# A change to a kernel

A Trainium2 kernel in raw Bass. Each change is traced through the code before it is run; then its result is given, and at the end why.

## The inputs

From the reference program:

~~~python
kernel_name = 'mk_decoder_preln_d1_seqx_r4_d495e4'
~~~

The reference program's inputs, by name, type and shape:

~~~text
x: float32 [2, 1024, 256]
ctx_1024: float32 [2, 154, 256]
fside_Bx16xSxS2_0: float32 [2, 16, 1024, 154]
mask_Bx16xSxS2_bk1: bool [2, 16, 1024, 154]
L0_attn_w_qkv: float32 [256, 768]
L0_attn_w_out: float32 [512, 256]
L0_attn_alpha: float32 [16]
L0_attn_beta: float32 [16]
L0_xattn_Wq: float32 [256, 1024]
L0_xattn_bq: float32 [1024]
L0_xattn_Wk: float32 [256, 1024]
L0_xattn_bk: float32 [1024]
L0_xattn_Wv: float32 [256, 1024]
L0_xattn_bv: float32 [1024]
L0_xattn_Wo: float32 [1024, 256]
L0_xattn_bo: float32 [256]
L0_ffn_gate_w: float32 [8, 256]
L0_ffn_gate_b: float32 [8]
L0_ffn_w1: float32 [8, 256, 352]
L0_ffn_b1: float32 [8, 352]
L0_ffn_w3: float32 [8, 256, 352]
L0_ffn_b3: float32 [8, 352]
L0_ffn_w2: float32 [8, 352, 256]
L0_ffn_b2: float32 [8, 256]
L0_ffn_sw1: float32 [256, 352]
L0_ffn_sb1: float32 [352]
L0_ffn_sw3: float32 [256, 352]
L0_ffn_sb3: float32 [352]
L0_ffn_sw2: float32 [352, 256]
L0_ffn_sb2: float32 [256]
~~~

## The kernel

This version passes the check below. Parts that the changes do not touch are left out, as marked.

~~~python
from collections import namedtuple
from contextlib import ExitStack
import numpy as np
import concourse.bass as bass
from concourse import mybir
ALU = mybir.AluOpType
ACT = mybir.ActivationFunctionType
AX = mybir.AxisListType
F32 = mybir.dt.float32
U8 = mybir.dt.uint8
I32 = mybir.dt.int32
U32 = mybir.dt.uint32
# ... lines 13 to 18 left out
NCH = 4
CT = 512
# ... lines 21 to 38 left out
        self.sem = sem
# ... lines 40 to 49 left out
        self.sem = sem
# ... lines 51 to 58 left out
    def wait_ge(self, sem, n):
        if n > self.past.get(id(sem), 0):
            self.engine.wait_ge(sem, n)
            self.past[id(sem)] = n
# ... lines 63 to 90 left out
NORMS = [(1, 0), (1, 1), (1, 2), (1, 3), (2, 0), (2, 1), (2, 2), (3, 0), (2, 3), (3, 1), (3, 2), (3, 3)]
SLOT = {kc: i % 3 for i, kc in enumerate(NORMS)}
BETWEEN = {2: (2, 2), 3: (3, 0), 4: (2, 3), 5: (3, 1), 7: (3, 2)}
FILL = {3: (0, 0), 4: (0, 1), 5: (1, 0), 6: (1, 1)}
# ... lines 95 to 113 left out
def decoder(nc, A, xs, zs, out):
    with ExitStack() as ctx:
# ... lines 116 to 121 left out
        pb = ctx.enter_context(nc.psum_tensor("pb", [P, 8, 512], F32))
        full = [sem(f"full{i}") for i in range(8)]
        free = [sem(f"free{i}") for i in range(8)]
        bank = Banks()
# ... lines 126 to 130 left out
        xnT = sb("xnT", [P, 3, 2, CT])
# ... lines 132 to 243 left out
        to_xs = sem("to_xs")
# ... lines 245 to 250 left out
        stat = signal("stat", [(kc, i, n) for kc in NORMS for i in range(4) for n in range(2)])
        rooted = signal("rooted", [(kc, n) for kc in NORMS for n in range(4)])
        normed = signal("normed", NORMS)
# ... lines 254 to 273 left out
        second = signal("second", range(NCH))
# ... lines 275 to 285 left out
        def spent(kc):
            k, c = kc
# ... lines 288 to 290 left out
        def _(e):
            w = Waits(e)
            def turned(k, c):
                for h in range(2):
                    u = bank.take(("xnT", k, c, h))
# ... lines 296 to 300 left out
                    b2 = NORMS.index((k, c)) % 2
# ... lines 302 to 304 left out
            def await_xnT(k, c):
                for h in range(2):
                    u = bank["xnT", k, c, h]
# ... lines 308 to 336 left out
            def project(c, name, blk, col):
                r = SLOT[1, c]
# ... lines 339 to 342 left out
                for k in range(2):
                    ins = e.matmul(pb[:, u.i, :], wqkv[:, k, col * P:(col + 1) * P], xnT[:, r, k, :],
# ... lines 345 to 373 left out
            def mixed(c, between=None):
                w.wait_ge(in_wout, 16)
                for h in range(2):
                    if h and between is not None:
# ... lines 378 to 388 left out
            def queries(u8, js=range(8)):
                c = u8 // 2
                r, cols = SLOT[2, c], slice(u8 % 2 * 256, u8 % 2 * 256 + 256)
                await_xnT(2, c)
                w.wait_ge(in_wq, 16)
                for j in js:
                    u = bank.take(("q", u8, j))
                    w.wait_ge(free[u.e], u.empty)
                    for k in range(2):
                        ins = e.matmul(pb[:, u.i, 0:256], wq[:, k, j * P:(j + 1) * P], xnT[:, r, k, cols],
# ... lines 399 to 418 left out
            def gate(c):
                r = SLOT[3, c]
                u = bank.take(("gate", c))
                await_xnT(3, c)
                w.wait_ge(in_sm, 224)
                w.wait_ge(free[u.e], u.empty)
                for k in range(2):
                    for i in range(4):
                        ins = e.matmul(pb[32 * i:32 * i + 32, u.i, 0:P], gw[:, k, :], xnT[:, r, k, i * P:(i + 1) * P],
                                       start=(k == 0), stop=(k == 1))
                ins.then_inc(full[u.i], 1)
            def gate_turned(c):
                u = bank.take(("gateT", c))
                d = bank["gate", c]
# ... lines 433 to 440 left out
                    lo = P * (8 * hf + n) if n < 8 else 2048 + P * (2 * hf + n - 8)
                    for q in range(2):
                        w.wait_ge(scaled.sem, scaled[2 * u8 + q, hf])
                        ins = e.transpose(pb[:, u.i, (2 * i + q) * P:(2 * i + q + 1) * P], wts[q][:, lo:lo + P],
                                          ident[:, :])
                ins.then_inc(full[u.i], 1)
            def product(u8, hf):
                b = u8 // 4
                uses = [u for g in range(2) for u in bank.take_pair(("av", u8, hf, g))]
                def turned_in(n):
                    d = bank["pT", u8, hf, n // 2]
                    w.wait_ge(free[d.i], d.drained)
                    return pT[:, hf, n, :]
                for n in range(8):
                    u, to = uses[n // 2], 64 * (n % 2 ^ n // 4)
                    w.wait_ge(free[u.e], u.empty)
                    e.matmul(pb[to:to + 64, u.i, 0:256], vm[b][:, 8 * hf + n, :], turned_in(n), start=True, stop=False)
                for g in range(2):
                    for r in (0, 2, 1, 3):
                        u, to = uses[2 * g + r // 2], 64 * (r % 2 ^ g)
                        ins = e.matmul(pb[to:to + 64, u.i, 0:256], vr[b][32 * r:32 * r + 32, 2 * hf + g, :],
                                       turned_in(8 + g)[32 * r:32 * r + 32, :], start=False, stop=True)
                        if r % 2:
                            ins.then_inc(full[u.i], 1)
            def values(u8, between, amid=None):
                for n in range(3):
                    d = bank["con", B - 1, n]
                    w.wait_ge(free[d.i], d.drained)
                for k in range(5):
# ... lines 470 to 478 stand in the diff
                    turned(*between)
                product(u8, 1)
            def combined(u8):
                w.wait_ge(in_wo, 32)
                for q in range(2):
                    u = bank.take(("wo", u8, q))
                    w.wait_ge(free[u.e], u.empty)
                    for j in range(8):
                        d = bank["av", u8, j // 4, j // 2 % 2, 0]
                        w.wait_ge(free[d.i], d.drained)
                        ins = e.matmul(pb[:, u.i, 0:D], oT[:, j, q * P:(q + 1) * P], wo[:, j, :],
                                       start=(j == 0), stop=(j == 7))
                    ins.then_inc(full[u.i], 1)
            def combined_by_halves(u8):
                tiles = [bank.take(("wo", u8, q)) for q in range(2)]
                for hf in range(2):
                    for q, u in enumerate(tiles):
                        w.wait_ge(free[u.e], u.empty)
                        for j in range(4 * hf, 4 * hf + 4):
                            d = bank["av", u8, hf, j // 2 % 2, 0]
                            w.wait_ge(free[d.i], d.drained)
                            ins = e.matmul(pb[:, u.i, 0:D], oT[:, j, q * P:(q + 1) * P], wo[:, j, :],
                                           start=(j == 0), stop=(j == 7))
                        if hf:
                            ins.then_inc(full[u.i], 1)
            def place(c):
                u = bank.take(("place", c))
                gt2 = gt[:, :, :].rearrange("p t n -> p (t n)")
                w.wait_ge(zeroed.sem, zeroed["ones"])
# ... lines 508 to 511 left out
            def shared_mm(c, half, third=None, amid=None):
                r, cols = SLOT[3, c], slice(half * 256, half * 256 + 256)
                await_xnT(3, c)
                w.wait_ge(in_sm, 224)
                for m, (lo, mw) in enumerate(MT):
                    u = bank.take(("sm", c, half, m))
                    w.wait_ge(free[u.e], u.empty)
                    for q, wm in enumerate((sw1, sw3)):
                        for k in range(2):
                            ins = e.matmul(pb[0:mw, u.i, q * 256:q * 256 + 256], wm[:, k, lo:lo + mw],
                                           xnT[:, r, k, cols], start=(k == 0), stop=(k == 1))
# ... lines 523 to 525 left out
            def shared_out(c, half, amid=None):
                for i in range(2):
                    u = bank.take(("so", c, half, i))
                    w.wait_ge(free[u.e], u.empty)
                    for m, (lo, mw) in enumerate(MT):
                        w.wait_ge(hZs.sem, hZs[c, half, m])
                        ins = e.matmul(pb[:, u.i, 0:D], hZof[2 * c + half][0:mw, m, i * P:(i + 1) * P],
                                       sw2[0:mw, m, :], start=(m == 0), stop=(m == 2))
                    ins.then_inc(full[u.i], 1)
                    if i == 0 and amid is not None:
                        amid()
# ... lines 537 to 542 left out
            for c in range(3):
                densum(c)
                project(c + 1, "k", 0, 2)
                if c == 0:
                    keys(7, 8)
                divided(c)
                scan_rest(c + 1)
                mixed(c, NORMS[c + 2] if c == 2 else None)
                if c < 2:
                    turned(*NORMS[c + 2])
                for b in CONTENTS[c]:
                    contents(b)
            queries(0, range(0, 4))
            densum(3)
            queries(0, range(4, 6))
            divided(3)
            queries(0, range(6, 8))
            scores(0)
            queries(1)
            mixed(3)
            turned(2, 1)
            for u8 in range(1, NU):
                gating = (u8 - 3) // 2 if u8 >= 3 and u8 % 2 else None
                scores(u8)
                if u8 < 7:
                    queries(u8 + 1)
                else:
                    shared_out(*FILL[6])
                values(u8 - 1, BETWEEN.get(u8), (lambda: place(u8 // 2 - 2)) if u8 in (4, 6) else None)
                if u8 - 1 in FILL and u8 < 7:
                    shared_out(*FILL[u8 - 1])
                if gating is not None:
# ... lines 575 to 581 stand in the diff
            combined_by_halves(7)
            shared_out(2, 0)
            shared_out(2, 1, lambda: turned(3, 3))
            gate(3)
# ... lines 586 to 592 stand in the diff
                w_reg[s] = e.value_load(sei[0:1, 0, s:s + 1], min_val=0, max_val=NE - 1)
            def rows_turned(s):
                u = bank.take(("xsT", s))
                w.wait_ge(in_row[s % NR], 16 * (s // NR + 1))
                w.wait_ge(free[u.e], u.empty)
                for k in range(2):
                    ins = e.transpose(pb[:, u.i, k * P:(k + 1) * P], xsl[:, s % NR, k * P:(k + 1) * P], ident[:, :])
                ins.then_inc(full[u.i], 1)
            def hidden(s):
                d = bank["xsT", s]
                w.wait_ge(free[d.i], d.drained)
                w.wait_ge(in_ew, 304)
                for q in range(2):
                    u = bank.take(("hid", s, q))
                    w.wait_ge(free[u.e], u.empty)
                    for k in range(2):
                        ins = e.matmul(pb[:, u.i, 0:F], xsT[:, s % 2, k, :],
                                       ew13[:, bass.ds(w_reg[s] * 1408 + q * 704 + k * F, F)],
                                       start=(k == 0), stop=(k == 1))
                    ins.then_inc(full[u.i], 1)
            def hidden_turned(s):
                u = bank.take(("hT", s))
                w.wait_ge(hsilu.sem, hsilu[s])
                w.wait_ge(free[u.e], u.empty)
                for m, (lo, mw) in enumerate(MT):
                    ins = e.transpose(pb[0:mw, u.i, m * P:(m + 1) * P], sZ[:, s % 2, lo:lo + mw], ident[:, :])
                ins.then_inc(full[u.i], 1)
            def results(s):
                u = bank.take(("y", s))
                d = bank["hT", s]
                w.wait_ge(free[d.i], d.drained)
                w.wait_ge(in_ew2, 256)
                w.wait_ge(free[u.e], u.empty)
                for m, (lo, mw) in enumerate(MT):
                    ins = e.matmul(pb[:, u.i, 0:D], sT[0:mw, s % 2, m, :],
# ... lines 628 to 633 stand in the diff
                if s == 0:
                    expert(0)
                if s < NS:
                    hidden(s)
                if s + 1 < NS:
                    expert(s + 1)
                if s == 0:
                    shared_out(3, 1)
                if 1 <= s <= NS:
                    hidden_turned(s - 1)
                if s >= 2:
                    results(s - 2)
        @block.scalar
        def _(e):
            w = Waits(e)
            def turned(k, c):
                r = SLOT[k, c]
                n = NORMS.index((k, c))
# ... lines 652 to 658 stand in the diff
            def normalise(k, c):
                n = NORMS.index((k, c))
                if n >= 2:
                    d = bank[("xnT", *NORMS[n - 2], 1)]
                    w.wait_ge(full[d.i], d.filled)
                    w.wait_ge(to_xs, 128 * sum(kc[0] == 3 for kc in NORMS[:n - 1]))
                w.wait_ge(rooted.sem, rooted[(k, c), 3])
                for i in range(2 if (k, c) in SPLIT else 4):
                    ins = e.activation(xn[:, n % 2, i, 0:D], x[:, 4 * c + i, :], ACT.Identity,
                                       bias=nm[:, n % 2, i:i + 1], scale=rs[:, n % 2, i:i + 1])
                ins.then_inc(*normed.next((k, c)))
            def keys(lo, hi):
                w.wait_ge(in_bqk, 16)
                for j in range(lo, hi):
                    u = bank["key", j]
                    w.wait_ge(full[u.i], u.filled)
                    e.activation(kT[:, :, j, :], pb[:, u.i, 0:PW].rearrange("p (b k) -> p b k", b=B), ACT.Identity,
                                 bias=bqk[:, 1, j:j + 1]).then_inc(free[u.i], 1)
            def contents(b):
                for n in range(2):
                    u = bank["con", b, n]
                    w.wait_ge(full[u.i], u.filled)
                    e.copy(vm[b][:, 8 * n:8 * n + 8, :], pb[:, u.i, :].rearrange("p (h n) -> p h n", h=8)
                           ).then_inc(free[u.i], 1)
                u = bank["con", b, 2]
                w.wait_ge(full[u.i], u.filled)
                e.copy(vr[b], pb[:, u.i, 0:256].rearrange("p (g n) -> p g n", g=4)).then_inc(free[u.i], 1)
            def scan(c, kinds):
                for name, blk in kinds:
# ... lines 688 to 728 left out
            def gate(c):
                d = bank["gateT", c]
                w.wait_ge(free[d.i], d.drained)
                e.activation(lg[:, :, :], lg[:, :, :], ACT.Exp).then_inc(*gatexp.next(c))
# ... lines 733 to 765 left out
            for c in range(3):
# ... lines 767 to 770 left out
                normalise(*NORMS[c + 2])
                scan(c + 1, PHI[2:4])
                turned(*NORMS[c + 2])
# ... lines 774 to 783 left out
            for u8 in range(1, NU):
                t0, t1 = 2 * u8, 2 * u8 + 1
                gating = u8 >= 3 and u8 % 2
# ... lines 787 to 790 left out
                if u8 in BETWEEN:
                    normalise(*BETWEEN[u8])
                if u8 not in BETWEEN:
                    exps(t0, range(0, 2))
                evacuate(u8 - 1, 1, 3, 5)
                if u8 in BETWEEN:
                    turned(*BETWEEN[u8])
                exps(t0, range(0 if u8 in BETWEEN else 2, 16))
                exps(t1, range(0, 2))
                if gating:
                    gate((u8 - 3) // 2)
                exps(t1, range(2, 8))
                if u8 in FILL:
                    shared_first(*FILL[u8])
                exps(t1, range(8, 16))
                if u8 in FILL:
                    shared_silu(*FILL[u8])
# ... lines 808 to 813 left out
            gate(3)
# ... lines 815 to 852 left out
        def _(e):
            w = Waits(e)
            def stats(k, c, lo=0, hi=4):
                n = NORMS.index((k, c))
                if k == 1:
                    w.wait_ge(in_x[c], 32 if c == 0 else 16)
                else:
                    d = bank[("mix", c, (hi - 1) // 2) if k == 2 else ("wo", 2 * c + (hi - 1) // 2, (hi - 1) % 2)]
                    w.wait_ge(free[d.i], d.drained)
                if n >= 2:
                    w.wait_ge(rooted.sem, rooted[NORMS[n - 2], 3])
                for i in range(lo, hi):
                    t = 4 * c + i
                    e.bn_stats(st[:, i, :], x[:, t, :]).then_inc(*stat.next(((k, c), i, 0)))
                    w.wait_ge(stat.sem, stat[(k, c), i, 0])
                    e.bn_aggr(mv[:, n % 2, i, :], st[:, i, :]).then_inc(*stat.next(((k, c), i, 1)))
            def normalise(k, c):
                n = NORMS.index((k, c))
                if n >= 2:
                    d = bank[("xnT", *NORMS[n - 2], 1)]
                    w.wait_ge(full[d.i], d.filled)
                    w.wait_ge(to_xs, 128 * sum(kc[0] == 3 for kc in NORMS[:n - 1]))
# ... lines 875 to 1001 left out
                w.wait_ge(raised.sem, raised[t])
                e.reciprocal(mx[:, t % 4, 3, :], mx[:, t % 4, 2, :]).then_inc(*summed.next(t))
            def product(u8, hf):
                w.wait_ge(in_bv, 16)
                if u8:
                    d = bank["wo", u8 - 1, 1]
                    w.wait_ge(full[d.i], d.filled)
                for i in range(2):
                    u, v = bank["av", u8, hf, i, 0], bank["av", u8, hf, i, 1]
                    w.wait_ge(full[u.i], u.filled)
                    w.wait_ge(full[v.i], v.filled)
                    j = 4 * hf + 2 * i
                    e.tensor_tensor(oT[:, j:j + 2, :], pb[:, u.i:u.i + 2, 0:256],
                                    bvT[:, j:j + 2].rearrange("p (j a) -> p j a", a=1).broadcast_to([P, 2, 256]),
                                    ALU.add).then_inc(free[u.i], 1)
            def attended(u8, qs=(0, 1)):
                w.wait_ge(xbo.sem, xbo[u8])
                for q in qs:
                    u = bank["wo", u8, q]
                    t = 2 * u8 + q
                    w.wait_ge(full[u.i], u.filled)
                    e.tensor_tensor(x[:, t, :], pb[:, u.i, 0:D], x[:, t, :], ALU.add).then_inc(free[u.i], 1)
            def step(op, *args, **kw):
                w.wait_ge(chain.sem, chain.count)
                op(*args, **kw).then_inc(*chain.next())
            def logits(c):
                u = bank["gate", c]
                w.wait_ge(full[u.i], u.filled)
                e.tensor_copy(gl[:, :], pb[:, u.i, 0:P]).then_inc(free[u.i], 1)
            def gate(c, amid=None):
# ... lines 1032 to 1038 stand in the diff
                w.wait_ge(chain.sem, chain.count)
                e.tensor_tensor(lg[:, :, :], lg4, per_token(gm[:, :]), ALU.subtract).then_inc(free[u.i], 1)
                w.wait_ge(gatexp.sem, gatexp[c])
                step(e.tensor_reduce, gm[:, :], lg[:, :, :], AX.X, ALU.add)
# ... lines 1043 to 1048 stand in the diff
                    step(e.tensor_tensor, gt[:, :, :], ga[:, :, :], per_token(gm[:, :]), ALU.is_ge)
                    step(e.tensor_tensor, gt[:, :, :], gt[:, :, :], per_expert(iot[:, :]), ALU.mult)
                    step(e.tensor_reduce, gm[:, :], gt[:, :, :], AX.X, ALU.max)
                    step(e.tensor_tensor, o, per_expert(iot[:, :]), per_token(gm[:, :]), ALU.is_equal)
                    step(e.tensor_tensor, gt[:, :, :], o, lg[:, :, :], ALU.mult)
                    step(e.tensor_reduce, wsel[:, i, :], gt[:, :, :], AX.X, ALU.add)
                    if i == 0:
                        step(e.scalar_tensor_tensor, out=ga[:, :, :], in0=o, scalar=-BIG, in1=ga[:, :, :],
                             op0=ALU.mult, op1=ALU.add)
                        if amid is not None:
                            amid()
                step(e.tensor_copy, xn[:, NORMS.index((3, c)) % 2, :, D + 1], wsel[:, 0, :])
                w.wait_ge(chain.sem, chain.count)
                e.tensor_tensor(gt[:, :, :], o1[:, 4 * c:4 * c + 4, :], o2[:, 4 * c:4 * c + 4, :], ALU.add
                                ).then_inc(*gated.next(c))
            def place(c):
                u = bank["place", c]
                w.wait_ge(zeroed.sem, zeroed["cnt"])
                step(e.tensor_copy, cnt[:, 0, :], cnt[:, 4, :])
                w.wait_ge(full[u.i], u.filled)
                for i in range(4):
                    step(e.tensor_tensor, cnt[:, i + 1, :], pb[:, u.i, 32 + NE * i:32 + NE * i + NE], cnt[:, i, :],
                         ALU.add)
                p4 = pb[:, u.i, 0:32].rearrange("p (t n) -> p t n", t=4)
                w.wait_ge(chain.sem, chain.count)
                e.tensor_tensor(ga[:, :, :], p4, cnt[:, 0:4, :], ALU.add).then_inc(free[u.i], 1)
                w.wait_ge(free[u.i], u.drained)
                step(e.tensor_tensor, ga[:, :, :], ga[:, :, :], per_expert(eoff[:, :]), ALU.add)
                for i, ox in enumerate((o1, o2)):
                    step(e.tensor_tensor, gt[:, :, :], ga[:, :, :], ox[:, 4 * c:4 * c + 4, :], ALU.mult)
# ... lines 1079 to 1088 left out
            def shared_act(c, half):
                n = 2 * c + half
                if n:
                    await_hZ(n)
                for m, (lo, mw) in enumerate(MT):
                    u = bank["sm", c, half, m]
                    w.wait_ge(hAs.sem, hAs[c, half, m])
                    e.scalar_tensor_tensor(out=hZof[n][0:mw, m, :], in0=pb[0:mw, u.i, 256:512],
                                           scalar=b13[0:mw, 1, m:m + 1], in1=hA[m][0:mw, :], op0=ALU.add, op1=ALU.mult
                                           ).then_inc(free[u.i], 1)
            def shared_held(c, half):
                n = 2 * c + half
                await_hZ(n)
                for m, (lo, mw) in enumerate(MT):
                    u = bank["sm", c, half, m]
                    d = bank["sm", (n - 1) // 2, (n - 1) % 2, m]
                    w.wait_ge(free[d.i], d.drained)
                    w.wait_ge(full[u.i], u.filled)
                    e.tensor_scalar(hA[m][0:mw, :], pb[0:mw, u.i, 0:256], b13[0:mw, 0, m:m + 1], None, ALU.add
                                    ).then_inc(*hBs.next((half, m)))
                    w.wait_ge(hBs.sem, hBs[half, m])
                    e.scalar_tensor_tensor(out=hZof[n][0:mw, m, :], in0=pb[0:mw, u.i, 256:512],
                                           scalar=b13[0:mw, 1, m:m + 1], in1=hA[m][0:mw, :], op0=ALU.add, op1=ALU.mult
                                           ).then_inc(free[u.i], 1)
            def shared_out(c, half):
                w.wait_ge(xsb.sem, xsb[c])
                for i in range(2):
                    t = 4 * c + 2 * half + i
                    u = bank["so", c, half, i]
                    w.wait_ge(full[u.i], u.filled)
# ... lines 1119 to 1124 stand in the diff
            for c in range(NCH):
                scan(c)
                for blk in range(2):
                    phi_of(c, "q", blk)
                if c:
                    mixed(c - 1)
                products(c, 0)
                if c < 2:
                    stats(1, c + 2)
                else:
                    stats(2, c - 2)
                densum(c)
                products(c, 1)
                divided(c)
            scores(0)
            scores(1)
            for t in range(2):
                for hs in heads_of(t):
                    mask(t, hs)
                    top(t, hs)
            total(0)
            mixed(3)
            def amid_gate():
                total(15)
                attended(6)
                shared_held(2, 1)
# ... lines 1151 to 1168 stand in the diff
                mask(t0, (0, H))
                top(t0, (0, H))
                if u8 == 7:
                    product(6, 0)
                mask(t1, (0, H))
                if u8 < 7:
                    product(u8 - 1, 0)
                if u8 in (4, 6):
                    place(u8 // 2 - 2)
                top(t1, (0, H))
                product(u8 - 1, 1)
                if gating is not None:
                    logits(gating)
                if u8 == 7:
                    shared_held(2, 0)
                total(t0)
# ... lines 1185 to 1197 stand in the diff
            n_e = cnt[:, 4, :]
            step(e.tensor_copy, nti[:, :], n_e)
            step(e.tensor_single_scalar, nti[:, :], nti[:, :], 7, ALU.logical_shift_right)
            step(e.tensor_copy, ntf[:, :], nti[:, :])
            step(e.tensor_tensor_scan, end[:, :], ones[:, 0:NE], ntf[:, :], 0.0, ALU.mult, ALU.add)
            step(e.tensor_scalar, jump[:, :], ntf[:, :], -1.0, float(RG // P), ALU.mult, ALU.add)
            step(e.tensor_tensor, cmpA, by_slot(slot[:, 0:NA], NA), by_end(end[:, :], NA), ALU.is_ge)
            step(e.tensor_reduce, seA[:, 0, :], cmpA, AX.X, ALU.add)
            step(e.tensor_tensor, cmpA, cmpA, by_end(jump[:, :], NA), ALU.mult)
# ... lines 1207 to 1213 stand in the diff
            shared_out(2, 0)
            step(e.tensor_scalar, end[:, :], end[:, :], float(NA), None, ALU.min)
            step(e.tensor_copy, early[:, 0:1], end[:, 0:1])
            step(e.tensor_tensor, early[:, 1:NE], end[:, 1:NE], end[:, 0:NE - 1], ALU.subtract)
            step(e.tensor_tensor, ntf2[:, 0:NA - 1], seA[:, 0, 1:NA], seA[:, 0, 0:NA - 1], ALU.is_gt)
            step(e.scalar_tensor_tensor, out=need[:, 1:NA], in0=ntf2[:, 0:NA - 1], scalar=16.0, in1=pace[:, 0:NA - 1],
                 op0=ALU.mult, op1=ALU.add)
            w.wait_ge(chain.sem, chain.count)
            e.tensor_copy(sei[:, :, 0:NA], seA).then_inc(*slots.next("early"))
            normalise(3, 3)
            shared_out(2, 1)
            logits(3)
            gate(3, lambda: shared_act(3, 0))
            shared_act(3, 1)
            place(3)
            step(e.tensor_tensor, ntf[:, :], n_e, eoff[:, :], ALU.add)
            w.wait_ge(chain.sem, chain.count)
            e.tensor_copy(prow[:, :], ntf[:, :]).then_inc(*prows.next(0))
            shared_out(3, 0)
            def late_ends():
                w.wait_ge(prows.sem, prows[0])
                step(e.scalar_tensor_tensor, out=ntf[:, :], in0=early[:, :], scalar=-float(P), in1=n_e,
                     op0=ALU.mult, op1=ALU.add)
                step(e.tensor_scalar, ntf[:, :], ntf[:, :], 127.0, None, ALU.add)
                step(e.tensor_copy, nti[:, :], ntf[:, :])
                step(e.tensor_single_scalar, nti[:, :], nti[:, :], 7, ALU.logical_shift_right)
                step(e.tensor_copy, ntf[:, :], nti[:, :])
                step(e.tensor_tensor_scan, end[:, :], ones[:, 0:NE], ntf[:, :], 0.0, ALU.mult, ALU.add)
            def late_jumps():
# ... lines 1243 to 1289 left out
            for s in range(NS + 2):
                if s < NS:
                    hidden(s)
                if s == 0:
                    shared_out(3, 1)
# ... lines 1295 to 1303 left out
        def _(e):
            w = Waits(e)
            def add_bo(u8):
                w.wait_ge(in_wo, 32)
                for h in range(2):
                    d = bank["xnT", 2, u8 // 2, h]
# ... lines 1310 to 1313 left out
            def rooting(k, c):
                n = NORMS.index((k, c))
                if n >= 2:
                    w.wait_ge(normed.sem, normed[NORMS[n - 2]])
                w.wait_ge(in_id, 32)
                w.wait_ge(stat.sem, stat[(k, c), 3, 1])
                mean, var = mv[:, n % 2, :, 0], mv[:, n % 2, :, 1]
                sd_, rs_, nm_ = sd[:, n % 2, :], rs[:, n % 2, :], nm[:, n % 2, :]
                e.tensor_tensor(sd_, var, cst[:, 0:1].broadcast_to([P, 4]), ALU.add).then_inc(*rooted.next(((k, c), 0)))
                e.tensor_tensor(nm_, mean, cst[:, 2:3].broadcast_to([P, 4]), ALU.mult).then_inc(*rooted.next(((k, c), 1)))
                w.wait_ge(rooted.sem, rooted[(k, c), 0])
                e.tensor_tensor(rs_, sd_, cst[:, 1:2].broadcast_to([P, 4]), ALU.pow).then_inc(*rooted.next(((k, c), 2)))
                w.wait_ge(rooted.sem, rooted[(k, c), 2])
                e.tensor_tensor(nm_, nm_, rs_, ALU.mult).then_inc(*rooted.next(((k, c), 3)))
            def scale(t):
                a4 = t % 4
                w.wait_ge(summed.sem, summed[t])
                w.wait_ge(zeroed.sem, zeroed[f"pad{t % 2}"])
                if t >= 2:
                    d = bank["pT", t // 2 - 1, 1, 4]
                    w.wait_ge(full[d.i], d.filled)
                main = wts[t % 2][:, 0:2048].rearrange("p (h k) -> p h k", h=H)
                rest = wts[t % 2][:, 2048:2560].rearrange("p (h k) -> p h k", h=H)
                for hf in range(2):
                    h8 = slice(8 * hf, 8 * hf + 8)
                    inv = mx[:, a4, 3, h8].rearrange("p (h a) -> p h a", a=1)
                    e.tensor_tensor(rest[:, h8, 0:SK - P], att[t % 3][:, h8, P:SK], inv.broadcast_to([P, 8, SK - P]),
                                    ALU.mult)
                    e.tensor_tensor(main[:, h8, :], att[t % 3][:, h8, 0:P], inv.broadcast_to([P, 8, P]), ALU.mult
                                    ).then_inc(*scaled.next((t, hf)))
            def scatter_rows(c, k, i):
                e.indirect_dma_start(
                    out=xs, out_offset=bass.IndirectOffsetOnAxis(ap=pos[:, c, k, i:i + 1].bitcast(U32), axis=0),
                    in_=xn[:, NORMS.index((3, c)) % 2, i, :], in_offset=None).then_inc(to_xs, 16)
            def second_weights(c):
                w.wait_ge(to_xs, 128 * c + 64)
                e.tensor_copy(xn[:, NORMS.index((3, c)) % 2, :, D + 1], wsel[:, 1, :]).then_inc(*second.next(c))
# ... lines 1351 to 1356 stand in the diff
                    add_bo(between)
                second_weights(c)
                for i in range(4):
                    scatter_rows(c, 1, i)
            def add_sb2(c):
                w.wait_ge(in_sm, 224)
                w.wait_ge(normed.sem, normed[3, c])
                if (3, c) in SPLIT:
                    w.wait_ge(helped.sem, helped[3, c])
                for t in range(4 * c, 4 * c + 4):
                    ins = e.tensor_tensor(x[:, t, :], x[:, t, :], sb2B, ALU.add)
                ins.then_inc(*xsb.next(c))
            e.memset(ones[:, :], 1.0).then_inc(*zeroed.next("ones"))
            e.memset(cnt[:, 4, :], 0.0).then_inc(*zeroed.next("cnt"))
            e.memset(wts[0][:, 2048:2560], 0.0).then_inc(*zeroed.next("pad0"))
            for kc in NORMS[0:6]:
                rooting(*kc)
            add_bo(0)
            d = bank["mix", 3, 1]
            w.wait_ge(full[d.i], d.filled)
            e.memset(wts[1][:, 2048:2560], 0.0).then_inc(*zeroed.next("pad1"))
            scale(0)
            for u8 in range(1, NU):
# ... lines 1380 to 1389 stand in the diff
                elif u8 < 7:
                    add_bo(u8 + 1)
                if gating:
                    add_sb2((u8 - 3) // 2)
# ... lines 1394 to 1399 stand in the diff
            second_weights(2)
            for i in range(4):
# ... lines 1402 to 1407 stand in the diff
            w.wait_ge(base_zs, 64)
            for s in range(NS):
                w.wait_ge(slots.sem, slots["early" if s < NA else "late"])
                v = e.value_load(need[0:1, s:s + 1], min_val=16, max_val=16 * (NS + 4)) if s not in (0, 1, 2, NA) else None
                w.wait_ge(yrow.sem, yrow[s])
                if s >= 2:
                    w.wait_ge(to_zs[s % 2], added(s - 2))
                if s in (1, 2, NA):
                    w.wait_ge(to_zs[(s - 1) % 2], added(s - 1))
                elif s:
                    e.wait_ge(to_zs[(s - 1) % 2], v)
                if s == NA:
                    w.wait_ge(base_zs3, 16)
                e.indirect_dma_start(
                    out=zs, out_offset=bass.IndirectOffsetOnAxis(ap=xsl[:, s % NR, D:D + 1].bitcast(U32), axis=0),
                    in_=sY[:, s % 4, :], in_offset=None, compute_op=ALU.add).then_inc(to_zs[s % 2], 16)
                if s < 4:
                    scatter_rows(3, 1, s)
        @block.sync
        def _(e):
            w = Waits(e)
            xv = A["x"].rearrange("b (t p) d -> p (b t) d", p=P)
            def fetch_side(t):
                s = t % 2
                if t >= 2:
                    d = bank["s", t - 2, 2, 0]
                    w.wait_ge(free[d.i], d.drained)
                e.dma_start(fs[:, s, :, :], A["fside"][t]).then_inc(in_fs[s], 16)
            def fetch_mask(t):
# ... lines 1437 to 1532 left out
            w.wait_ge(to_xs, 128 * 3)
# ... lines 1534 to 1545 left out
            w.wait_ge(to_xs, 128 * NCH)
# ... lines 1547 to 1615 left out
~~~

## The check

Each version is built for the chip and then run in the instruction-level simulator with its race detector on. The run must end, and the outputs must be finite and agree with the reference within bounds. A version can fail by a data race, a semaphore race, a deadlock, NaN or inf, wrong values, a read of memory that it has not written, or a refusal by the build. The simulator fills memory that was never written with NaN and refuses most reads of bytes that still belong to an earlier tile. The race detector takes semaphore waits and drains, with what follows from them, as order. Queue order serves between TensorE's matmuls and transposes, except in the row-tile case below; on another engine it does not order a compute instruction's write after an earlier compute instruction's read, whatever the distance. It also counts as data races, when nothing orders them, two engines on one PSUM bank and 32-partition quadrant, reads included; two matmuls from different row tiles of one tiling mode into one bank and quadrant; and two Pool instructions in which different Q7 cores both read or both write the same 16 partitions, the cores being counted from each operand's start partition. A wait on an engine's compute instruction covers its earlier compute instructions. Most reads of SBUF or PSUM bytes last written under another tensor's name are refused, padding included.

## Change 1, to the kernel above

~~~diff
--- before.py
+++ after.py
@@ -470,9 +470,9 @@
                     weights_turned(u8, 0, k)
                 for k in range(3):
                     weights_turned(u8, 1, k)
+                product(u8, 0)
                 if amid is not None:
                     amid()
-                product(u8, 0)
                 for k in range(3, 5):
                     weights_turned(u8, 1, k)
                 if between is not None:
@@ -575,7 +575,10 @@
                     gate(gating)
                 if u8 in FILL or u8 == 7:
                     shared_mm(*FILL.get(u8, (2, 0)), 1 if gating is not None else None, lambda: gate_turned(gating))
-                combined(u8 - 1)
+                if u8 == 1:
+                    combined_by_halves(0)
+                else:
+                    combined(u8 - 1)
             shared_mm(2, 1)
             values(7, None)
             place(2)
@@ -586,7 +589,6 @@
             shared_mm(3, 0, 0, lambda: gate_turned(3))
             shared_mm(3, 1)
             place(3)
-            shared_out(3, 0)
             w_reg = {}
             def expert(s):
                 w.wait_ge(slots.sem, slots["early" if s < NA else "late"])
@@ -628,6 +630,7 @@
                                    ew2[0:mw, bass.ds(w_reg[s] * 768 + m * D, D)], start=(m == 0), stop=(m == 2))
                 ins.then_inc(full[u.i], 1)
             rows_turned(0)
+            shared_out(3, 0)
             for s in range(NS + 2):
                 if s + 1 < NS:
                     rows_turned(s + 1)
@@ -652,7 +655,7 @@
                 if n >= 3:
                     d = spent(NORMS[n - 3])
                     w.wait_ge(full[d.i], d.filled)
-                for h in range(2):
+                for h in range(1 if n == 0 else 2):
                     u = bank["xnT", k, c, h]
                     w.wait_ge(full[u.i], u.filled)
                     e.copy(xnT[:, r, h, :], pb[:, u.i, :]).then_inc(free[u.i], 1)
@@ -1032,7 +1035,7 @@
                 u = bank["gateT", c]
                 lg4 = pb[:, u.i, 0:P].rearrange("p (t n) -> p t n", t=4)[:, :, 0:NE]
                 w.wait_ge(in_sm, 224)
-                w.wait_ge(to_xs, 128 * c)
+                w.wait_ge(to_xs, 128 * sum(kc[0] == 3 for kc in NORMS[:NORMS.index((3, c)) - 1]))
                 e.tensor_copy(xn[:, NORMS.index((3, c)) % 2, :, D].bitcast(I32), tokid[:, 4 * c:4 * c + 4]).then_inc(*chain.next())
                 w.wait_ge(full[u.i], u.filled)
                 step(e.tensor_reduce, gm[:, :], lg4, AX.X, ALU.max)
@@ -1043,6 +1046,8 @@
                 step(e.reciprocal, gm[:, :], gm[:, :])
                 step(e.tensor_tensor, lg[:, :, :], lg[:, :, :], per_token(gm[:, :]), ALU.mult)
                 step(e.tensor_tensor, ga[:, :, :], lg[:, :, :], per_expert(gbB[:, :]), ALU.add)
+                if c:
+                    w.wait_ge(second.sem, second[c - 1])
                 for i, ox in enumerate((o1, o2)):
                     o = ox[:, 4 * c:4 * c + 4, :]
                     step(e.tensor_reduce, gm[:, :], ga[:, :, :], AX.X, ALU.max)
@@ -1119,6 +1124,9 @@
                     e.tensor_tensor(x[:, t, :], pb[:, u.i, 0:D], x[:, t, :], ALU.add).then_inc(free[u.i], 1)
             stats(1, 0)
             normalise(1, 0)
+            u = bank["xnT", 1, 0, 1]
+            w.wait_ge(full[u.i], u.filled)
+            e.tensor_copy(xnT[:, SLOT[1, 0], 1, :], pb[:, u.i, :]).then_inc(free[u.i], 1)
             stats(1, 1)
             decays()
             keys()
@@ -1151,18 +1159,21 @@
             for u8 in range(1, NU):
                 t0, t1 = 2 * u8, 2 * u8 + 1
                 gating = (u8 - 3) // 2 if u8 >= 3 and u8 % 2 else None
+                if u8 == 7:
+                    stats(3, 2, 2, 4)
                 scores(t0)
                 if u8 > 1:
                     total(t0 - 1)
                     scores(t1)
                 else:
+                    stats(2, 2, 0, 2)
                     scores(t1, range(0, 2))
                     total(1)
                     scores(t1, range(2, 3))
-                    stats(2, 2)
+                    stats(2, 2, 2, 4)
                 if u8 == 4:
                     stats(2, 3)
-                if gating is not None:
+                if gating is not None and u8 < 7:
                     stats(3, gating, 2, 4)
                 if u8 == 7:
                     shared_out(*FILL[6])
@@ -1185,13 +1196,14 @@
                 if u8 - 1 in FILL and u8 < 7:
                     shared_out(*FILL[u8 - 1])
                 if gating is not None:
-                    gate(gating, amid_gate if u8 == 7 else None)
-                if u8 in FILL:
+                    gate(gating, amid_gate if u8 == 7 else lambda: shared_act(*FILL[u8]))
+                elif u8 in FILL:
                     shared_act(*FILL[u8])
                 if u8 in (2, 4, 6):
                     stats(3, u8 // 2 - 1, 0, 2)
                 if u8 < 7:
                     attended(u8 - 1)
+            stats(3, 3, 0, 2)
             for hf in range(2):
                 product(7, hf)
             place(2)
@@ -1207,7 +1219,6 @@
             step(e.tensor_reduce, seA[:, 1, :], cmpA, AX.X, ALU.add)
             step(e.tensor_tensor, seA[:, 1, :], seA[:, 1, :], slot[:, 0:NA], ALU.add)
             step(e.tensor_scalar, seA[:, 1, :], seA[:, 1, :], float(P), None, ALU.mult)
-            stats(3, 3, 0, 2)
             for q in range(2):
                 attended(7, (q,))
                 stats(3, 3, 2 + q, 3 + q)
@@ -1351,6 +1362,7 @@
                 w.wait_ge(second.sem, second[c])
             def scatter(c, between=None):
                 w.wait_ge(placed.sem, placed[c])
+                w.wait_ge(to_xs, 128 * c)
                 for i in range(4):
                     scatter_rows(c, 0, i)
                 if between is not None:
@@ -1380,10 +1392,12 @@
                 gating = u8 >= 3 and u8 % 2
                 if u8 == 2:
                     rooting(2, 2)
+                if u8 == 7:
+                    rooting(3, 2)
                 scale(2 * u8 - 1)
                 if u8 == 1:
                     add_bo(1)
-                if u8 > 2 and u8 in BETWEEN:
+                if 2 < u8 < 7 and u8 in BETWEEN:
                     rooting(*BETWEEN[u8])
                 if u8 in (4, 6):
                     scatter(u8 // 2 - 2, u8 + 1)
@@ -1394,6 +1408,7 @@
                 scale(2 * u8)
             scale(15)
             w.wait_ge(placed.sem, placed[2])
+            w.wait_ge(to_xs, 128 * 2)
             for i in range(4):
                 scatter_rows(2, 0, i)
             rooting(3, 3)
@@ -1402,6 +1417,7 @@
                 scatter_rows(2, 1, i)
             add_sb2(3)
             w.wait_ge(placed.sem, placed[3])
+            w.wait_ge(to_xs, 128 * 3)
             for i in range(4):
                 scatter_rows(3, 0, i)
             second_weights(3)
~~~

### Trace

1. Hunks in order.
- PE `values`: `product(u8, 0)` goes before `amid()` (place); the bank order of av and place swaps at u8 4 and 6.
- PE u8=1: `combined_by_halves(0)` replaces `combined(0)`; touches wo, oT and two wo banks.
- PE tail: `shared_out(3, 0)` goes behind `rows_turned(0)`.
- Scalar `turned` at n=0 copies h=0 only. Vector gains the h=1 copy, with full/free of bank xnT(1,0,1).
- Vector `gate`: a lower to_xs wait, and a new wait on `second[c-1]`.
- Vector stats (2,2), (3,2) and (3,3) are split or moved. `shared_act` goes inside gate at u8 3 and 5.
- Pool: to_xs waits before scatters; `rooting(3, 2)` ahead of `scale(13)`.

2. Place order. Vector runs `product(u8 - 1, 0)` before `place(u8 // 2 - 2)`, so PE now issues in the order vector drains. The place matmul for c=0 (u8=4) needs gate(0), which vector ran at u8=3. `product` needs pT banks k 0..4 of half 0, all transposed earlier in `values`. Use numbers come from `take`, and the other engines look them up by key. The body of `Banks.take_pair` is left out, so its behaviour at another starting bank cannot be checked.

3. Is wo read before its DMA lands? `combined` has `w.wait_ge(in_wo, 32)`; `combined_by_halves` has none, and call 0 is now the first reader of wo. Pool runs `add_bo(0)`, whose first line is `w.wait_ge(in_wo, 32)`, before `scale(0)`. Pool's Waits object has passed nothing on in_wo in the printed lines, so the wait is emitted. PE `values(0)` then waits `scaled[2 * u8 + q, hf]` before its transposes, and those precede the wo matmuls. The chain DMA, Pool wait, scaled increment, PE wait orders the read, and the detector counts what follows from waits.

4. Are the halves sound as accumulations? The two tiles sit in different banks, start is j=0 and stop is j=7, so interleaving them clears no bits of the other. Half 0 waits the av(0,0) drains and half 1 the av(0,1) drains. Both full increments come in half 1, q=1 last. Vector's next `product` waits wo(0,1) full before rewriting oT, which covers every oT read.

5. rows_turned(0) before shared_out(3,0): can vector stall on `so` while row 0 needs vector? Row 0 needs in_row[0]. The sync wait printed ahead of that region is to_xs 384. Those increments come from Pool scatter 2, which needs placed[2], rooting(3,3) and second_weights(2). Vector gives stats(3,3) and place(2) before its `shared_out(3, 0)`. The chunk 3 k=1 scatters need `yrow[s]`, so early rows cannot depend on to_xs 512. The sync lines themselves are left out. PE `shared_out(3,0)` needs hZs, which scalar gives after shared_act(3,0), run inside gate(3), earlier on vector.

6. The xnT h=1 copy. Scalar reads the h=0 bank and vector the h=1 bank, and they write different xnT columns. `await_xnT` looks up both h, and vector increments `free[u.i]` exactly once in scalar's stead. At n=3 scalar rewrites slot 0 after `spent(NORMS[0])` is full, a PE reader that had awaited both halves. Can vector block here for ever? The transpose needs normed (1,0) and vector's helper share, both depending only on stats(1,0) and normalise(1,0), already issued. PE's opening lines are left out; nothing printed puts a vector-drained bank ahead of that transpose. PSUM source and SBUF destination are legal for `tensor_copy` on vector.

7. to_xs in gate. NORMS indices of (3,0..3) are 7, 9, 10, 11. Sums over [:6], [:8], [:9], [:10] are 0, 1, 1, 2, so the waits are 0, 128, 128, 256 (formerly 0, 128, 256, 384). xn slots are 1, 1, 0, 1. Slot 0 column D had no scatter before (3,2). Slot 1 for (3,3) was last scattered by chunk 1, finished at 256. Column D+1 follows the same slots, second_weights(1) included.

8. Could later increments meet the lower waits? Pool now waits to_xs 128·c before each chunk's first scatter: 128, 256, 384. Chunk 2 cannot add before 256 is complete, so wait 256 has one meaning, and likewise 128. Sync's 384 is protected by the wait before scatter 3. These waits cover DMAs already issued, so none hangs.

9. wsel: Pool's second_weights(c-1) reads `wsel[:, 1, :]`, formerly covered by 128·c. The new wait on `second[c - 1]` stands before the loop that writes wsel. For c=3, second[2] needs rooting(3,3) on Pool, whose stats vector issued before gate(3). No cycle. pos is indexed by c.

10. Stats order. The stat signal follows NORMS. Vector issues (2,2)0-1, (2,2)2-3, (3,0)0-1 at u8=2, (3,0)2-3 at 3, (2,3) and (3,1)0-1 at 4, (3,1)2-3 at 5, (3,2)0-1 at 6, (3,2)2-3 at 7, then (3,3). The order is unbroken. (2,2)0-1 waits mix(2,0), drained by mixed(2). (3,2)2-3 waits wo(5,1), drained by attended(5) at u8=6. (3,3)0-1 waits wo(6,1), drained in `amid_gate`.

11. st reuse: an earlier aggr of index i must be finished before bn_stats rewrites st[:, i]. For i 0 to 2, the former norm's wait on bn_stats i+1 covers it. For i=3, the new norm's first stat wait covers it. mv reuse is held by rooted[n-2], for (3,3) rooted (3,1) from Pool u8=5.

12. rooting(3,2) before scale(13): does stats(3,2)2-3 need scale(13)? It is at the top of vector's u8=7, ahead of `total(t0 - 1)`, and depends on wo(5), whose weights were scaled in scale(10) and scale(11). No loop. The old call is excluded by `2 < u8 < 7`, so rooted advances once and in order.

13. shared_act inside gate, u8 3 and 5: it waits hAs from scalar. Scalar's gate Exp needs the gateT drain, which vector issues before amid. PE's third sm tile follows gate_turned, which needs `logits` and the drain of its own bank's previous use. Its buffers hA and hZof are apart from ga, gt, lg, and the next `step` rewaits chain. The `elif` runs it once at even u8.

14. Weighing. The riskiest new access is the wo read in `combined_by_halves(0)` without its own wait; Pool's `w.wait_ge(in_wo, 32)` before `scale(0)` closes it through scaled. The lower to_xs waits are closed by slot parity, `second[c - 1]` and Pool's new waits. What remains is in lines left out: pair allocation, the PE opening and the sync row loads. No printed line gives a failure, so the forecast is that it passes.

Verdict before the run: it passes the check (chance of passing: 84 in 100).

### Result

The version passed the check. It also gave the right result on a Trainium2 chip.

## Why change 1 passed

A near version failed with a semaphore race:

~~~text
SemaphoreRace: Pool (I-9337) increments semaphore 147:to_xs from 256 to 272 and is not ordered after Activation (I-5767)'s wait for it >= 256, which can be met by Pool (I-9290) (incremented it to 208), Pool (I-9293) (incremented it to 224), Pool (I-9296) (incremented it to 240), Pool (I-9299) (incremented it to 256) and also by Pool (I-9293) (incremented it to 224), Pool (I-9296) (incremented it to 240), Pool (I-9299) (incremented it to 256) and this update: on hardware the wait may pass after either.
~~~

From that version to this one:

~~~diff
--- before.py
+++ after.py
@@ -1363,4 +1363,5 @@
             def scatter(c, between=None):
                 w.wait_ge(placed.sem, placed[c])
+                w.wait_ge(to_xs, 128 * c)
                 for i in range(4):
                     scatter_rows(c, 0, i)
@@ -1408,4 +1409,5 @@
             scale(15)
             w.wait_ge(placed.sem, placed[2])
+            w.wait_ge(to_xs, 128 * 2)
             for i in range(4):
                 scatter_rows(2, 0, i)
@@ -1416,4 +1418,5 @@
             add_sb2(3)
             w.wait_ge(placed.sem, placed[3])
+            w.wait_ge(to_xs, 128 * 3)
             for i in range(4):
                 scatter_rows(3, 0, i)
~~~

The easiest place to break was the count on `to_xs`. `gate(2)` used to wait `128 * c` = 256 before it led to `placed[2]`, and Pool waits `placed[2]` before chunk 2's scatters. That chain kept chunk 2's increments behind the full 256. This change lowers the wait to 128 for c=2, and from 384 to 256 for c=3.

In the near version nothing else held Pool back. Its message has Pool I-9337 raising `to_xs` from 256 to 272, unordered against an Activation wait for 256, likely the one in `normalise(3, 3)`. One early increment from chunk 2 could stand in for an unfinished row of chunk 1. That wait guards the rewrite of `xn` slot 1, which chunk 1's scatters read.

`w.wait_ge(to_xs, 128 * 2)` now stands before chunk 2's first scatter, so no chunk 2 increment exists until all 256 have landed. `128 * 3` does the same for sync's 384, and `128 * c` in `scatter` for 128.

The deciding rule comes from the message: a wait must not be satisfiable by different increments. The Trainium skill's DMA page gives the hardware reason: DMAs sharing one semaphore finish independently, and later completions can fill the count.

The trace in hindsight. The forecast was right. Step 8 decided it: "Chunk 2 cannot add before 256 is complete" is what the near version's message turns on. Steps 7 and 9 recount correctly: waits 0, 128, 128, 256 and slots 1, 1, 0, 1, with `second[c - 1]` guarding `wsel`. Step 14 ranked the `wo` read first, whereas the near version broke on `to_xs`, which that step named second. Steps 2, 5, 6 and 13 rested in part on left-out lines: `take_pair`, the sync row loads, PE's opening and `spent`, and the place of `gate_turned` inside `shared_mm`. The pass and the correct chip result settle those doubts for this version.

To carry over. When a wait on a DMA-counted semaphore is lowered or removed, list every other engine's wait on that semaphore, and check that the issuer of the next batch is still ordered, by some path, after the full earlier count or after that wait.
